# A change to a kernel

A Trainium2 kernel in raw Bass. Each change is traced through the code before it is run; then its result is given, and at the end why.

## The inputs

From the reference program:

~~~python
kernel_name = 'mk_seq_preln_d1_jaxref_r8_0cb931'
~~~

The reference program's inputs, by name, type and shape:

~~~text
L0_attn_x: float32 [4, 512, 128]
L0_attn_W_B: float32 [128, 128]
L0_attn_b_B: float32 [128]
L0_attn_W_C: float32 [128, 128]
L0_attn_b_C: float32 [128]
L0_attn_W_dt1: float32 [128, 32]
L0_attn_b_dt1: float32 [32]
L0_attn_W_dt2: float32 [32, 128]
L0_attn_b_dt2: float32 [128]
L0_attn_omega_base: float32 [128]
L0_attn_D: float32 [128]
L0_attn_W_out: float32 [128, 128]
L0_attn_b_out: float32 [128]
L0_ffn_Wr: float32 [8, 128]
L0_ffn_W1: float32 [8, 512, 128]
L0_ffn_W2: float32 [8, 128, 512]
L0_ffn_W3: float32 [8, 512, 128]
~~~

## The kernel

This version passes the check below. Parts that the changes do not touch are left out, as marked.

~~~python
from contextlib import ExitStack
import math
import numpy as np
import concourse.bass as bass
from concourse import mybir
P = 128
F32 = mybir.dt.float32
F32R = mybir.dt.float32r
BF16 = mybir.dt.bfloat16
I32 = mybir.dt.int32
U32 = mybir.dt.uint32
ALU = mybir.AluOpType
ACT = mybir.ActivationFunctionType
AX = mybir.AxisListType
BATCH, SEQ, DIM = 4, 512, 128
TOKENS = BATCH * SEQ
NT = TOKENS // P
TB = SEQ // P
EXPERTS, FF = 8, 512
# ... lines 20 to 31 stand in the diff
        def sb(name, shape, dt=F32):
            return ctx.enter_context(nc.sbuf_tensor(name, shape, dt))
        def sem(name):
            return ctx.enter_context(nc.semaphore(name))
        bank = [ctx.enter_context(nc.psum_tensor(f"bank{i}", [P, 512], F32)) for i in range(8)]
        wB, wC, wO = sb("wB", [P, DIM]), sb("wC", [P, DIM]), sb("wO", [P, DIM])
        wd1t, wd2, bd1 = sb("wd1t", [32, DIM]), sb("wd2", [32, DIM]), sb("bd1", [32, 1])
        wdt, bdt = sb("wdt", [P, DIM]), sb("bdt", [P, 1])
        wR = sb("wR", [P, EXPERTS])
        w_e0 = sb("w_e0", [P, 3 * FF])
# ... lines 42 to 58 stand in the diff
        xnT = sb("xnT", [P, TOKENS])
        one = sb("one", [P, SEQ])
        x2 = xt
        xn2 = sb("xn2", [P, TB, DIM])
# ... lines 63 to 85 stand in the diff
        HELD = 5
        with ExitStack() as early:
            def eb(name, shape, dt=F32):
                return early.enter_context(nc.sbuf_tensor(name, shape, dt))
            eb("held", [P, HELD * SPLIT])
            r_pos = eb("r_pos", [P, TOKENS])
            r_log = eb("r_log", [P, TOKENS])
            r_abs, cum, kph, tph = (eb(n, [P, SEQ]) for n in ("r_abs", "cum", "kph", "tph"))
            names = ("nf", "naf", "sn", "cs", "cc", "csn", "mr", "mi", "ret")
            nf, naf, sn, cs, cc, csn, mr, mi, ret = (eb(n, [P, SEQ]) for n in names)
            cont = eb("cont", [P, TOKENS])
            CmT = eb("CmT", [P, TOKENS])
        wx = sb("wx", [P, NE, 2, 3 * FF], F32R)
        xs = sb("xs", [P, 2, ROW])
        xh, xl = sb("xh", [P, 2, P], F32R), sb("xl", [P, 2, P], F32R)
        hN = sb("hN", [P, 2, FF])
        hh, hl = sb("hh", [P, 2, FF], F32R), sb("hl", [P, 2, FF], F32R)
        ys = sb("ys", [P, TILES * DIM])
        s_xb = [sem(f"s_x{b}") for b in range(BATCH)]
# ... lines 105 to 124 stand in the diff
        xs_T, xh_ready, xl_ready, hh_ready, dgate, dh1_mm, dh_mm, dsil, dh, dh_T, hl_ready, dy_mm, dy, dtok = (
            sem(n) for n in ("xs_T", "xh_ready", "xl_ready", "hh_ready", "dgate", "dh1_mm", "dh_mm", "dsil", "dh", "dh_T", "hl_ready", "dy_mm", "dy", "dtok"))
        s_out = sem("s_out")
        def batch(t, b):
            return t[:, bass.ds(b * SEQ, SEQ)]
        def tiles(t, b):
            return t[:, bass.ds(b * TB, TB), :]
        def hold(eng):
            eng.wait_ge(c_id, 1)
        scr_tiles = scratch.rearrange("(t p) c -> t p c", p=P)
        block = ctx.enter_context(nc.Block())
        @block.sync
        def _(sp):
            for b in range(BATCH):
                sp.dma_start(xt[:, b * TB:(b + 1) * TB, :],
                             x[b * SEQ:(b + 1) * SEQ, :].rearrange("(j p) d -> p j d", p=P)).then_inc(s_xb[b], 16)
            sp.dma_start(row[:], rows.partition_broadcast(P)).then_inc(s_v, 16)
            sp.wait_ge(s_w, 16 * 8)
            sp.dma_start(w_e0[:], w_ff[:, 0:3 * FF]).then_inc(s_e0, 16)
            def load_expert(e):
                sp.dma_start(stage[:, (e - 1) % 2, :], w_ff[:, e * 3 * FF:(e + 1) * 3 * FF]).then_inc(s_st[(e - 1) % 2], 16)
# ... lines 146 to 160 stand in the diff
            with sp.Fori(1, TILES // 2) as i:
                for q in range(2):
                    t = 2 * i + q
                    sp.wait_ge(xs_T, t - 1)
                    sp.wait_ge(dgate, t - 1)
                    sp.wait_ge(dtok, t - 1)
                    load_tile(t, q)
        @block.gpsimd
        def _(pool):
            pool.memset(ident[:], 0.0).then_inc(c_ones, 1)
            pool.memset(ones_bf[:], 1.0).then_inc(c_ones, 1)
            pool.memset(minus_half[:], -0.5).then_inc(c_ones, 1)
            pool.memset(one[:], 1.0).then_inc(c_ones, 1)
            pool.wait_ge(c_ones, 4)
            pool.affine_select(out=ident[:], in_=ident[:], compare_op=ALU.not_equal, fill=1.0, base=0,
                               pattern=[[-1, P]], channel_multiplier=1).then_inc(c_id, 1)
            pool.affine_select(out=tri[:], in_=ones_bf[:], compare_op=ALU.is_ge, fill=0.0, base=-1,
                               pattern=[[1, P]], channel_multiplier=-1).then_inc(c_pool, 1)
            pool.memset(half_pi[:], math.pi / 2).then_inc(c_pool, 1)
            pool.memset(zrow[:], 0.0).then_inc(zeros_set, 1)
            pool.wait_ge(ln1_var, 1)
# ... lines 182 to 196 stand in the diff
                for q in range(2):
                    b = 2 * i + q
                    pool.tensor_tensor(xnD[:, q, :, :], tiles(xn, b), row[:, 0:1, :].to_broadcast([P, TB, DIM]), ALU.mult).then_inc(pstep, 1)
                    flat = tiles(xt, b)
                    pool.tensor_tensor(flat, flat, row[:, 1:2, :].to_broadcast([P, TB, DIM]), ALU.add).then_inc(pstep, 1)
                    pool.wait_ge(pstep, 2 * b + 2)
                    pool.tensor_tensor(spare[:], minus_half[:, 0:1], minus_half[:, 0:1], ALU.mult)
                    pool.tensor_tensor(flat, flat, xnD[:, q, :, :], ALU.add).then_inc(base_done, 1)
            def low_parts(e):
# ... lines 206 to 223 stand in the diff
                pool.wait_ge(dy, t + 1)
                pool.indirect_dma_start(out, bass.IndirectOffsetOnAxis(ytok[:, t:t + 1], 0),
                                        ys[:, t * DIM:(t + 1) * DIM], None, bounds_check=TOKENS - 1,
                                        oob_is_err=False, compute_op=ALU.add).then_inc(s_out, 16)
            pool.wait_ge(s_out, 16 * TILES)
        @block.scalar
        def _(act):
# ... lines 231 to 264 left out
            def phase(b, first=False):
                act.wait_ge(nf_done, b + 1)
                if not first:
                    act.wait_ge(ret_done, b)
                act.activation(naf[:], nf[:], ACT.Abs).then_inc(naf_done, 1)
                act.activation(sn[:], nf[:], ACT.Sin, scale=-TWO_PI).then_inc(sin_done, 1)
                act.wait_ge(naf_done, b + 1)
                act.activation(cs[:], naf[:], ACT.Sin, scale=-TWO_PI, bias=half_pi[:, 0:1]).then_inc(cos_done, 1)
            def high_parts(e):
                q = (e - 1) % 2
                act.wait_ge(s_st[q], 16 * ((e + 1) // 2))
                act.activation(wx[:, e - 1, 0, :], stage[:, q, :], ACT.Copy).then_inc(w_hi, 1)
            def keep_norm(b, first=False):
                hold(act)
                act.wait_ge(xn2_done, b + 1)
                act.activation(tiles(pay, b)[:, :, 0:DIM], xn2[:], ACT.Copy).then_inc(pay_done, 1)
                hold(act)
                act.wait_ge(xn2_T, b + 1)
                act.activation(batch(xn2T, b), bank[5][:], ACT.Copy).then_inc(xn2T_ready, 1)
                if not first:
                    act.wait_ge(lg_mm, b)
                act.activation(xn2S[:], bank[5][:], ACT.Copy).then_inc(xn2S_ready, 1)
            def silu0(b, k, first=False):
                act.wait_ge(h_mm, KF * b + k + 1)
                if not first or k >= 2:
                    act.wait_ge(h_done, KF * b + k - 1)
                act.activation(sil[:, k % 2, :], bank[2 * (k % 2)][:], ACT.Silu).then_inc(sil_done, 1)
            def keep_y0(b):
# ... lines 293 to 327 stand in the diff
                act.wait_ge(s_xs[q], 16 * (i + 1))
                if not first:
                    act.wait_ge(dh_mm, t - 1)
                act.activation(xh[:, q, :], bank[5][:, 0:P], ACT.Copy).then_inc(xh_ready, 1)
                act.activation(gt[:, bass.ds(t, 1)], xs[:, q, DIM:DIM + 1], ACT.Copy).then_inc(dgate, 1)
# ... lines 333 to 373 left out
        def _(pe):
            mm = pe.matmul
# ... lines 376 to 381 left out
            def turn(b, first=False):
# ... lines 383 to 385 left out
                for j in range(TB):
                    last = pe.transpose(bank[4 * (b % 2)][:, j * P:(j + 1) * P], xn[:, b * TB + j, :], ident[:])
# ... lines 388 to 405 left out
            def out_proj(b, first=False):
                pe.wait_ge(ret_done, b + 1)
                if not first:
                    pe.wait_ge(x2_done, b)
                for j in range(TB):
                    last = mm(bank[4][:, j * DIM:(j + 1) * DIM], ret[:, j * P:(j + 1) * P], wO[:], start=True, stop=True)
                last.then_inc(y_mm, 1)
            def turn2(b, first=False):
                pe.wait_ge(xn2_done, b + 1)
                if not first:
                    pe.wait_ge(xn2S_ready, b)
                for j in range(TB):
                    last = pe.transpose(bank[5][:, j * P:(j + 1) * P], xn2[:, j, :], ident[:])
                last.then_inc(xn2_T, 1)
# ... lines 420 to 426 stand in the diff
            def hidden0(b, k, first=False):
                if not first or k >= 2:
                    pe.wait_ge(h_done, KF * b + k - 1)
                pair = 2 * (k % 2)
                mm(bank[pair][:], w_e0[:, k * P:(k + 1) * P], batch(xn2T, b), start=True, stop=True)
                mm(bank[pair + 1][:], w_e0[:, FF + k * P:FF + (k + 1) * P], batch(xn2T, b), start=True, stop=True).then_inc(h_mm, 1)
            def down0(b, first=False):
                pe.wait_ge(h_done, KF * (b + 1))
                if not first:
                    pe.wait_ge(y0_done, b)
                for j in range(TB):
                    for k in range(KF):
# ... lines 439 to 453 stand in the diff
            pe.wait_ge(s_e0, 16)
# ... lines 455 to 470 stand in the diff
            def turn_x(t, q, i, first=False):
                pe.wait_ge(s_xs[q], 16 * (i + 1))
                if not first:
                    pe.wait_ge(xl_ready, t)
                pe.transpose(bank[5][:, 0:P], xs[:, q, 0:DIM], ident[:]).then_inc(xs_T, 1)
            PARTS = ((0, 0), (1, 0), (0, 1))
            def weights(e, part, at, n):
                return wx[:, bass.ds(e, 1), part, at:at + n].rearrange("p o n -> p (o n)")
            def up(bk, m, e, t, q):
                for n, (low, part) in enumerate(PARTS):
                    last = mm(bank[bk][:], (xh, xl)[low][:, q, :], weights(e, part, m * FF, FF), start=(n == 0), stop=(n == 2))
# ... lines 482 to 484 left out
            def turn_h(t, q, first=False):
# ... lines 486 to 488 left out
                for k in range(KF):
                    last = pe.transpose(bank[4 + 2 * q][:, k * P:(k + 1) * P], hN[:, q, k * P:(k + 1) * P], ident[:])
                last.then_inc(dh_T, 1)
            def down(t, q, first=False):
# ... lines 493 to 497 left out
                for k in range(KF):
                    for low, part in PARTS:
                        last = mm(bank[7][:, 0:DIM], (hh, hl)[low][:, q, k * P:(k + 1) * P],
# ... lines 501 to 527 left out
            t = TILES - 1
            tile_step(t, 1, 0, more=False)
# ... lines 530 to 534 left out
        def _(dve):
            count = [0]
            def link(ins):
# ... lines 538 to 566 stand in the diff
                dve.wait_ge(abs_done, b + 1)
                dve.tensor_scalar(batch(r_pos, b), bank[1][:], bdt[:, 0:1], 0.0, ALU.add, ALU.max).then_inc(pos_done, 1)
                dve.wait_ge(b_mm, b + 1)
                dve.scalar_tensor_tensor(out=batch(cont, b), in0=bank[2][:], scalar=vec[:, 0:1], in1=batch(xnT, b),
# ... lines 571 to 610 stand in the diff
                dve.wait_ge(y_mm, b + 1)
# ... lines 612 to 742 stand in the diff
                                  ALU.add).then_inc(dtok, 1)
            def low_x(t, q, first=False):
                dve.wait_ge(xh_ready, t + 1)
                if not first:
                    dve.wait_ge(dh_mm, t - 1)
                dve.tensor_tensor(xl[:, q, :], bank[5][:, 0:P], xh[:, q, :].bitcast(F32), ALU.subtract).then_inc(xl_ready, 1)
            def low_h(t, q, first=False):
# ... lines 750 to 752 left out
                dve.tensor_tensor(hl[:, q, :], bank[4 + 2 * q][:], hh[:, q, :].bitcast(F32), ALU.subtract).then_inc(hl_ready, 1)
# ... lines 754 to 783 left out
def kernel(**a):
# ... lines 785 to 789 left out
    put = {
# ... lines 791 to 800 left out
        "w_ff": np.stack([w1.transpose(2, 0, 1), w3.transpose(2, 0, 1),
                          w2.reshape(EXPERTS, DIM, KF, P).transpose(3, 0, 2, 1).reshape(P, EXPERTS, FF)],
                         axis=2).reshape(P, EXPERTS * 3 * FF),
    }
    nc = _bacc.Bacc("TRN2", target_bir_lowering=False, num_devices=1)
    arrays, args = {}, []
    for name, v in put.items():
        v = np.ascontiguousarray(v)
# ... lines 809 to 815 stand in the diff
~~~

## The check

Each version is built for the chip and then run in the instruction-level simulator with its race detector on. The run must end, and the outputs must be finite and agree with the reference within bounds. A version can fail by a data race, a semaphore race, a deadlock, NaN or inf, wrong values, a read of memory that it has not written, or a refusal by the build. The simulator fills memory that was never written with NaN and refuses most reads of bytes that still belong to an earlier tile. The race detector takes semaphore waits and drains, with what follows from them, as order. Queue order serves between TensorE's matmuls and transposes, except in the row-tile case below; on another engine it does not order a compute instruction's write after an earlier compute instruction's read, whatever the distance. It also counts as data races, when nothing orders them, two engines on one PSUM bank and 32-partition quadrant, reads included; two matmuls from different row tiles of one tiling mode into one bank and quadrant; and two Pool instructions in which different Q7 cores both read or both write the same 16 partitions, the cores being counted from each operand's start partition. A wait on an engine's compute instruction covers its earlier compute instructions. Most reads of SBUF or PSUM bytes last written under another tensor's name are refused, padding included.

## Change 1, to the kernel above

~~~diff
--- before.py
+++ after.py
@@ -20,12 +20,15 @@
 NE = EXPERTS - 1
 KF = FF // P
 TILES = (TOKENS + NE * (P - 1)) // P
-SLOTS = TILES * P
+REGION = NT
+TAIL = TILES - TOKENS // P
+SORTED = NE * REGION + TAIL
 ROW = DIM + 2
 TOKENS_OFF = 2 * TOKENS
 EPS = 1e-5
 SET_LN_EXP, SET_SILU_SIN = 6, 18
 MAGIC = 1.5 * 2.0 ** 23
+ZROWS = 2
 TWO_PI = 6.283185
 def build(nc, x, vecs, b_dt1, rows, w_b, w_c, w_dt1t, w_dt2, w_out, w_rt, w_ff, out, scratch):
     with ExitStack() as ctx:
@@ -42,17 +45,18 @@
         stage = sb("stage", [P, 2, 3 * FF])
         vec = sb("vec", [P, 4])
         turn = sb("turn", [P, 1])
+        RANKS_AT = TB * EXPERTS
         half_pi = sb("half_pi", [P, 1])
         row = sb("row", [P, 2, DIM])
         ident = sb("ident", [P, P])
         tri = sb("tri", [P, P], BF16)
         ones_bf = sb("ones_bf", [P, P], BF16)
-        zrow = sb("zrow", [P, ROW])
+        zrow = sb("zrow", [P, ZROWS * ROW])
         minus_half = sb("minus_half", [P, NT])
         xt = sb("xt", [P, NT, DIM])
         st = sb("st", [P, NT, 6])
-        mean, rstd, vpe = sb("mean", [P, NT]), sb("rstd", [P, NT]), sb("vpe", [P, NT])
-        t_a, t_b, t_c = sb("t_a", [P, NT]), sb("t_b", [P, NT]), sb("t_c", [P, NT])
+        mv = sb("mv", [P, NT, 2])
+        rstd, vpe = sb("rstd", [P, NT]), sb("vpe", [P, NT])
         xn = sb("xn", [P, NT, DIM])
         xnD = sb("xnD", [P, 2, TB, DIM])
         spare = sb("spare", [P, 1])
@@ -63,23 +67,26 @@
         xn2T = xn[:].rearrange("p j d -> p (j d)")
         xn2S = sb("xn2S", [P, SEQ])
         pay = sb("pay", [P, NT, ROW])
-        lg = sb("lg", [P, NT, EXPERTS])
         sil = sb("sil", [P, 2, FF])
         hT0 = sb("hT0", [P, KF, SEQ])
         y0 = xnT[:].rearrange("p (j d) -> p j d", d=DIM)
-        ex, eq, oh, pos3 = sb("ex", [P, NT, EXPERTS]), sb("eq", [P, NT, NE]), sb("oh", [P, NT, NE]), sb("pos3", [P, NT, NE])
-        oh_bf = sb("oh_bf", [P, NT, NE], BF16)
-        mx8, mx7, zs = sb("mx8", [P, NT]), sb("mx7", [P, NT]), sb("zs", [P, NT])
-        p0, pm, g0 = sb("p0", [P, NT]), sb("pm", [P, NT]), sb("g0", [P, NT])
-        eidx = sb("eidx", [P, NT, NE])
-        tok = sb("tok", [P, NT])
-        tot, carry, fresh = sb("tot", [P, NE, NT]), sb("carry", [P, NE, NT]), sb("fresh", [P, NE, NT])
-        cnt, ntile, tends, tbase = (sb(n, [P, NE]) for n in ("cnt", "ntile", "tends", "tbase"))
-        pos = sb("pos", [P, NT])
+        ex = sb("ex", [P, NT, EXPERTS + 1])
+        eq, pos3 = sb("eq", [P, TB, NE]), sb("pos3", [P, TB, NE])
+        oh = sb("oh", [P, NT, NE], BF16)
+        seen = sb("seen", [P, NE], BF16)
+        seen_b = sb("seen_b", [P, NE])
+        mx8, mx7, mn = sb("mx8", [P, TB]), sb("mx7", [P, TB]), sb("mn", [P, TB])
+        zs, pr, gs = sb("zs", [P, TB]), sb("pr", [P, TB, 2]), sb("gs", [P, TB])
+        g0 = sb("g0", [P, NT])
+        eidx = sb("eidx", [P, TB, NE])
+        starts, magic_starts = sb("starts", [P, NE]), sb("magic_starts", [P, NE])
+        ntile, spare_tiles, tends = (sb(n, [P, NE]) for n in ("ntile", "spare_tiles", "tends"))
+        pos = sb("pos", [P, TB])
         pos_i = sb("pos_i", [P, NT], I32)
         tno = sb("tno", [P, TILES, NE])
-        tcmp, texp = sb("tcmp", [P, TILES, NE]), sb("texp", [P, TILES])
+        tcmp, texp, tskip = sb("tcmp", [P, TILES, NE]), sb("texp", [P, TILES]), sb("tskip", [P, TILES])
         expert_of = sb("expert_of", [P, TILES], I32)
+        place_of = sb("place_of", [P, TILES], I32)
         gt = sb("gt", [P, TILES])
         ytok = sb("ytok", [P, TILES], I32)
         SPLIT = 2 * 3 * FF
@@ -105,20 +112,22 @@
         s_w, s_v, s_e0, s_zero, w_hi, w_lo = (sem(n) for n in ("s_w", "s_v", "s_e0", "s_zero", "w_hi", "w_lo"))
         s_st = [sem("s_st0"), sem("s_st1")]
         c_ones, c_id, c_pool, c_dve = sem("c_ones"), sem("c_id"), sem("c_pool"), sem("c_dve")
-        zeros_set = sem("zeros_set")
+        zeros_set, seen_set, tok_set = sem("zeros_set"), sem("seen_set"), sem("tok_set")
         wdt_mm, wdt_sb, bdt_sb = sem("wdt_mm"), sem("wdt_sb"), sem("bdt_sb")
         ln1_var, ln1_rstd, dstep = sem("ln1_var"), sem("ln1_rstd"), sem("dstep")
         xn_ready, xn_T, xnT_ready = sem("xn_ready"), sem("xn_T"), sem("xnT_ready")
         dt_mm, b_mm, c_mm = sem("dt_mm"), sem("b_mm"), sem("c_mm")
         pos_done, abs_done, exp_done, log_done = sem("pos_done"), sem("abs_done"), sem("exp_done"), sem("log_done")
         cont_done, cm_done, pstep, base_done = sem("cont_done"), sem("cm_done"), sem("pstep"), sem("base_done")
-        att, nf_done, naf_done, sin_done, cos_done = sem("att"), sem("nf_done"), sem("naf_done"), sem("sin_done"), sem("cos_done")
+        nf_done, naf_done, sin_done, cos_done = sem("nf_done"), sem("naf_done"), sem("sin_done"), sem("cos_done")
         ret_done, y_mm, x2_done = sem("ret_done"), sem("y_mm"), sem("x2_done")
         ln2_var, ln2_rstd, xn2_done = sem("ln2_var"), sem("ln2_rstd"), sem("xn2_done")
-        xn2S_ready, lnstep = sem("xn2S_ready"), sem("lnstep")
-        xn2_T, xn2T_ready, pay_done, lg_mm, lg_done = sem("xn2_T"), sem("xn2T_ready"), sem("pay_done"), sem("lg_mm"), sem("lg_done")
+        xn2S_ready = sem("xn2S_ready")
+        xn2_T, xn2T_ready, pay_done, lg_mm = sem("xn2_T"), sem("xn2T_ready"), sem("pay_done"), sem("lg_mm")
         h_mm, sil_done, h_done, y0_mm, y0_done = sem("h_mm"), sem("sil_done"), sem("h_done"), sem("y0_mm"), sem("y0_done")
-        rt, rt_exp, oh_done, rank_mm, pos_ready, experts_ready = (sem(n) for n in ("rt", "rt_exp", "oh_done", "rank_mm", "pos_ready", "experts_ready"))
+        rt_exp, oh_done, seen_done, rank_mm, rank_read, pos_ready = (
+            sem(n) for n in ("rt_exp", "oh_done", "seen_done", "rank_mm", "rank_read", "pos_ready"))
+        experts_ready, places_ready = sem("experts_ready"), sem("places_ready")
         z_ready, pay_gate, s_sort = sem("z_ready"), sem("pay_gate"), sem("s_sort")
         base_out, s_base = sem("base_out"), sem("s_base")
         s_xs = [sem("s_xs0"), sem("s_xs1")]
@@ -146,15 +155,17 @@
             load_expert(1)
             load_expert(2)
             sp.wait_ge(zeros_set, 1)
-            sp.dma_start(scratch.rearrange("(p t) c -> p t c", p=P),
-                         zrow[:].rearrange("p (o c) -> p o c", o=1).to_broadcast([P, TILES, ROW])).then_inc(s_zero, 16)
+            sp.dma_start(scratch.rearrange("(p t c) d -> p t (c d)", p=P, c=ZROWS),
+                         zrow[:].rearrange("p (o c) -> p o c", o=1).to_broadcast([P, SORTED // ZROWS, ZROWS * ROW])).then_inc(s_zero, 16)
             for e in range(3, EXPERTS):
                 sp.wait_ge(w_lo, e - 2)
                 load_expert(e)
             sp.wait_ge(base_out, BATCH)
             sp.dma_start(out.rearrange("(j p) d -> p j d", p=P), y0).then_inc(s_base, 16)
             def load_tile(t, q):
-                sp.dma_start(xs[:, q, :], scr_tiles[t]).then_inc(s_xs[q], 16)
+                place = sp.value_load(place_of[0:1, bass.ds(t, 1)], min_val=0, max_val=SORTED - 1)
+                sp.dma_start(xs[:, q, :], scr_tiles[bass.ds(place, 1)].rearrange("o p c -> (o p) c")).then_inc(s_xs[q], 16)
+            sp.wait_ge(places_ready, 1)
             sp.wait_ge(s_sort, 16 * NT)
             for t in range(2):
                 load_tile(t, t)
@@ -182,15 +193,17 @@
             for b in range(BATCH):
                 of = slice(b * TB, (b + 1) * TB)
                 pool.tensor_tensor(rstd[:, of], vpe[:, of], minus_half[:, of], ALU.pow).then_inc(ln1_rstd, 1)
-            pool.iota(eidx[:], pattern=[[0, NT], [1, NE]], base=0, channel_multiplier=0,
+            pool.iota(eidx[:], pattern=[[0, TB], [1, NE]], base=0, channel_multiplier=0,
                       allow_small_or_imprecise_dtypes=True).then_inc(c_pool, 1)
-            pool.iota(tok[:], pattern=[[P, NT]], base=-TOKENS_OFF, channel_multiplier=1,
+            pool.iota(starts[:], pattern=[[REGION, NE]], base=0, channel_multiplier=0,
                       allow_small_or_imprecise_dtypes=True).then_inc(c_pool, 1)
             pool.iota(tno[:], pattern=[[1, TILES], [0, NE]], base=0, channel_multiplier=0,
                       allow_small_or_imprecise_dtypes=True).then_inc(c_pool, 1)
-            pool.memset(fresh[:], 1.0).then_inc(c_pool, 1)
-            pool.wait_ge(c_pool, 6)
-            pool.memset(fresh[:, :, 0:1], 0.0).then_inc(c_pool, 1)
+            pool.iota(pay[:, :, DIM + 1:DIM + 2], pattern=[[P, NT], [0, 1]], base=-TOKENS_OFF, channel_multiplier=1,
+                      allow_small_or_imprecise_dtypes=True).then_inc(tok_set, 1)
+            pool.wait_ge(c_pool, 5)
+            pool.tensor_copy(seen[:], starts[:]).then_inc(seen_set, 1)
+            pool.tensor_scalar(magic_starts[:], starts[:], MAGIC, None, ALU.add).then_inc(seen_set, 1)
             pool.wait_ge(s_v, 16)
             pool.wait_ge(xn_ready, BATCH)
             with pool.Fori(0, BATCH // 2) as i:
@@ -206,18 +219,26 @@
                 pool.wait_ge(w_hi, e)
                 pool.tensor_tensor(wx[:, e - 1, 1, :], stage[:, (e - 1) % 2, :],
                                    wx[:, e - 1, 0, :].bitcast(F32), ALU.subtract).then_inc(w_lo, 1)
-            for b, experts in enumerate(((1, 2), (), (3, 4), (5, 6, 7))):
+            def sort_rows(b):
+                pool.wait_ge(pay_gate, b + 1)
+                pool.wait_ge(pay_done, b + 1)
+                pool.wait_ge(pos_ready, b + 1)
+                for j in range(b * TB, (b + 1) * TB):
+                    pool.indirect_dma_start(scratch, bass.IndirectOffsetOnAxis(pos_i[:, j:j + 1], 0),
+                                            pay[:, j, :], None).then_inc(s_sort, 16)
+            low_parts(1)
+            for b, experts in enumerate(((2, 3), (4,), (5,), (6,))):
                 pool.wait_ge(ln2_var, b + 1)
                 pool.tensor_tensor(rstd[:, 0:TB], vpe[:, 0:TB], minus_half[:, 0:TB], ALU.pow).then_inc(ln2_rstd, 1)
+                if b == 1:
+                    pool.wait_ge(tok_set, 1)
+                    pool.wait_ge(s_zero, 16)
+                if b:
+                    sort_rows(b - 1)
                 for e in experts:
                     low_parts(e)
-            pool.wait_ge(pay_gate, 2)
-            pool.wait_ge(pay_done, BATCH)
-            pool.wait_ge(pos_ready, 1)
-            pool.wait_ge(s_zero, 16)
-            for j in range(NT):
-                pool.indirect_dma_start(scratch, bass.IndirectOffsetOnAxis(pos_i[:, j:j + 1], 0),
-                                        pay[:, j, :], None).then_inc(s_sort, 16)
+            sort_rows(BATCH - 1)
+            low_parts(7)
             pool.wait_ge(s_base, 16)
             for t in range(TILES):
                 pool.wait_ge(dtok, t + 1)
@@ -293,35 +314,32 @@
                 hold(act)
                 act.wait_ge(y0_mm, b + 1)
                 act.activation(tiles(y0, b), bank[7][:].rearrange("p (j d) -> p j d", j=TB), ACT.Copy).then_inc(y0_done, 1)
+            def exponentials(b):
+                act.wait_ge(z_ready, b + 1)
+                act.activation(tiles(ex, b), tiles(ex, b), ACT.Exp).then_inc(rt_exp, 1)
             act.wait_ge(c_pool, 2)
-            def steady(b, first=False, last=False):
-                silu0(b - 1, 0, first)
-                silu0(b - 1, 1, first)
-                keep_norm(b)
-                if not last:
-                    phase(b + 1)
-                silu0(b - 1, 2, first)
-                silu0(b - 1, 3, first)
-                keep_y0(b - 1)
             phase(0, True)
+            high_parts(1)
             phase(1)
-            high_parts(1)
             high_parts(2)
             keep_norm(0, True)
-            steady(1, first=True)
+            exponentials(0)
             high_parts(3)
-            high_parts(4)
-            for b in range(2, BATCH - 1):
-                steady(b)
-                high_parts(5)
-            high_parts(6)
-            steady(BATCH - 1, last=True)
-            high_parts(7)
-            act.wait_ge(z_ready, 1)
-            act.activation(ex[:], ex[:], ACT.Exp).then_inc(rt_exp, 1)
+            for b in range(1, BATCH):
+                if b + 1 < BATCH:
+                    phase(b + 1)
+                silu0(b - 1, 0, b == 1)
+                silu0(b - 1, 1, b == 1)
+                keep_norm(b)
+                silu0(b - 1, 2, b == 1)
+                silu0(b - 1, 3, b == 1)
+                exponentials(b)
+                keep_y0(b - 1)
+                high_parts(b + 3)
             for k in range(KF):
                 silu0(BATCH - 1, k)
             keep_y0(BATCH - 1)
+            high_parts(7)
             def turn_x(t, q, i, first=False):
                 hold(act)
                 act.wait_ge(xs_T, t + 1)
@@ -420,7 +438,8 @@
             def logits(b, first=False):
                 pe.wait_ge(xn2S_ready, b + 1)
                 if not first:
-                    pe.wait_ge(lg_done, b)
+                    pe.wait_ge(z_ready, b)
+                    pe.wait_ge(rank_read, b)
                 for j in range(TB):
                     last = mm(bank[6][:, j * EXPERTS:(j + 1) * EXPERTS], xn2S[:, j * P:(j + 1) * P], wR[:], start=True, stop=True)
                 last.then_inc(lg_mm, 1)
@@ -439,15 +458,26 @@
                         last = mm(bank[7][:, j * DIM:(j + 1) * DIM], hT0[:, k, j * P:(j + 1) * P],
                                   w_e0[:, 2 * FF + k * DIM:2 * FF + (k + 1) * DIM], start=(k == 0), stop=(k == KF - 1))
                 last.then_inc(y0_mm, 1)
-            def steady(b, first=False):
-                out_proj(b)
-                hidden0(b - 1, 0, first)
-                hidden0(b - 1, 1, first)
-                turn2(b)
-                hidden0(b - 1, 2, first)
-                logits(b)
-                hidden0(b - 1, 3, first)
-                down0(b - 1, first)
+            def ranks(b):
+                pe.wait_ge(oh_done, b + 1)
+                pe.wait_ge(z_ready, b + 1)
+                if b:
+                    pe.wait_ge(seen_done, b)
+                else:
+                    pe.wait_ge(seen_set, 1)
+                at = RANKS_AT
+                past = seen[:].rearrange("p (o e) -> p o e", o=1).to_broadcast([P, TB, NE])
+                mm(bank[6][:, at:at + TB * NE], tri[:], tiles(oh, b), start=True, stop=False)
+                mm(bank[6][:, at:at + TB * NE], ones_bf[:], past, start=False, stop=False)
+                for j in range(TB - 1):
+                    after = oh[:, b * TB + j:b * TB + j + 1, :].to_broadcast([P, TB - 1 - j, NE])
+                    last = mm(bank[6][:, at + (j + 1) * NE:at + TB * NE], ones_bf[:], after, start=False, stop=(j == TB - 2))
+                if b == BATCH - 1:
+                    at += TB * NE
+                    mm(bank[6][:, at:at + NE], ones_bf[:], seen[:], start=True, stop=False)
+                    for j in range(TB):
+                        last = mm(bank[6][:, at:at + NE], ones_bf[:], oh[:, b * TB + j, :], start=False, stop=(j == TB - 1))
+                last.then_inc(rank_mm, 1)
             out_proj(0, True)
             turn2(0, True)
             logits(0, True)
@@ -455,16 +485,19 @@
             pe.wait_ge(pos_done, BATCH)
             pe.wait_ge(cont_done, BATCH)
             pe.wait_ge(cm_done, BATCH)
-            steady(1, True)
-            with pe.Fori(2, BATCH) as b:
-                steady(b)
+            for b in range(1, BATCH):
+                out_proj(b)
+                hidden0(b - 1, 0, b == 1)
+                ranks(b - 1)
+                hidden0(b - 1, 1, b == 1)
+                turn2(b)
+                hidden0(b - 1, 2, b == 1)
+                logits(b)
+                hidden0(b - 1, 3, b == 1)
+                down0(b - 1, b == 1)
             hidden0(BATCH - 1, 0)
+            ranks(BATCH - 1)
             hidden0(BATCH - 1, 1)
-            pe.wait_ge(oh_done, 1)
-            pe.wait_ge(lg_done, BATCH)
-            flat = oh_bf[:].rearrange("p j e -> p (j e)")
-            mm(bank[6][:, 0:NT * NE], tri[:], flat, start=True, stop=True)
-            mm(bank[6][:, NT * NE:2 * NT * NE], ones_bf[:], flat, start=True, stop=True).then_inc(rank_mm, 1)
             hidden0(BATCH - 1, 2)
             hidden0(BATCH - 1, 3)
             down0(BATCH - 1)
@@ -538,29 +571,24 @@
                 count[0] += 1
                 ins.then_inc(dstep, 1)
                 dve.wait_ge(dstep, count[0])
-            def statistics(n, step):
-                half = [st[:, 0:n, c:c + 1].rearrange("p n o -> p (n o)") for c in (1, 2, 4, 5)]
-                step(dve.tensor_tensor(t_a[:, 0:n], half[0], half[2], ALU.add))
-                step(dve.tensor_tensor(t_b[:, 0:n], half[0], half[2], ALU.subtract))
-                step(dve.tensor_tensor(t_c[:, 0:n], half[1], half[3], ALU.add))
-                step(dve.tensor_tensor(t_b[:, 0:n], t_b[:, 0:n], t_b[:, 0:n], ALU.mult))
-                step(dve.tensor_scalar(mean[:, 0:n], t_a[:, 0:n], 0.5, None, ALU.mult))
-                step(dve.tensor_scalar(t_c[:, 0:n], t_c[:, 0:n], 1.0 / DIM, EPS, ALU.mult, ALU.add))
-                return dve.scalar_tensor_tensor(out=vpe[:, 0:n], in0=t_b[:, 0:n], scalar=0.25, in1=t_c[:, 0:n],
-                                                op0=ALU.mult, op1=ALU.add)
+            def statistics(n):
+                for j in range(n):
+                    last = dve.bn_aggr(mv[:, j, :], st[:, j, :])
+                link(last)
+                return dve.tensor_scalar(vpe[:, 0:n], mv[:, 0:n, 1:2].rearrange("p n o -> p (n o)"), EPS, None, ALU.add)
             for b in range(BATCH):
                 dve.wait_ge(s_xb[b], 16)
                 for j in range(b * TB, (b + 1) * TB):
                     last = dve.bn_stats(st[:, j:j + 1, :], xt[:, j:j + 1, :])
             link(last)
-            statistics(NT, link).then_inc(ln1_var, 1)
+            statistics(NT).then_inc(ln1_var, 1)
             dve.wait_ge(wdt_sb, 1)
             dve.tensor_tensor(bdt[:], bank[1][:, DIM:DIM + 1], vec[:, 2:3], ALU.add).then_inc(bdt_sb, 1)
             dve.tensor_scalar(turn[:], vec[:, 3:4], 1.0 / (2.0 * math.pi), None, ALU.mult).then_inc(c_dve, 1)
             def normalise(b):
                 dve.wait_ge(ln1_rstd, b + 1)
                 for j in range(b * TB, (b + 1) * TB):
-                    last = dve.tensor_scalar(xn[:, j, :], xt[:, j, :], mean[:, j:j + 1], rstd[:, j:j + 1],
+                    last = dve.tensor_scalar(xn[:, j, :], xt[:, j, :], mv[:, j, 0:1], rstd[:, j:j + 1],
                                              ALU.subtract, ALU.mult)
                 last.then_inc(xn_ready, 1)
             def contents(b):
@@ -571,40 +599,30 @@
                                          op0=ALU.add, op1=ALU.mult).then_inc(cont_done, 1)
             for b in range(BATCH):
                 normalise(b)
-            def steps(sem, b, per):
-                n = [0]
-                def step(ins):
-                    n[0] += 1
-                    assert n[0] <= per
-                    ins.then_inc(sem, 1)
-                    dve.wait_ge(sem, per * b + n[0])
-                return step
-            def att_steps(b):
-                return steps(att, b, 9)
-            def phases(b, step, first=False):
+            def phases(b):
                 dve.wait_ge(log_done, b + 1)
-                step(dve.tensor_tensor_scan(cum[:], batch(r_pos, b), batch(r_log, b), 0.0, ALU.add, ALU.add))
+                link(dve.tensor_tensor_scan(cum[:], batch(r_pos, b), batch(r_log, b), 0.0, ALU.add, ALU.add))
                 dve.tensor_scalar(tph[:], cum[:], turn[:, 0:1], None, ALU.mult)
-                step(dve.tensor_scalar(kph[:], cum[:], turn[:, 0:1], MAGIC, ALU.mult, ALU.add))
-                if not first:
+                link(dve.tensor_scalar(kph[:], cum[:], turn[:, 0:1], MAGIC, ALU.mult, ALU.add))
+                if b:
                     dve.wait_ge(sin_done, b)
                     dve.wait_ge(naf_done, b)
                 dve.scalar_tensor_tensor(out=nf[:], in0=kph[:], scalar=MAGIC, in1=tph[:],
                                          op0=ALU.subtract, op1=ALU.subtract).then_inc(nf_done, 1)
-            def memory_sin(b, step):
+            def memory_sin(b):
                 dve.wait_ge(sin_done, b + 1)
-                step(dve.tensor_tensor(csn[:], batch(cont, b), sn[:], ALU.mult))
-                step(dve.tensor_tensor_scan(mi[:], one[:], csn[:], 0.0, ALU.mult, ALU.add))
-            def memory_cos(b, step):
+                link(dve.tensor_tensor(csn[:], batch(cont, b), sn[:], ALU.mult))
+                link(dve.tensor_tensor_scan(mi[:], one[:], csn[:], 0.0, ALU.mult, ALU.add))
+            def memory_cos(b):
                 dve.wait_ge(cos_done, b + 1)
-                step(dve.tensor_tensor(cc[:], batch(cont, b), cs[:], ALU.mult))
-                step(dve.tensor_tensor_scan(mr[:], one[:], cc[:], 0.0, ALU.mult, ALU.add))
-            def retrieve(b, step, first=False):
-                step(dve.tensor_tensor(csn[:], mi[:], sn[:], ALU.mult))
-                step(dve.tensor_tensor(cc[:], mr[:], cs[:], ALU.mult))
-                step(dve.tensor_tensor(mr[:], cc[:], csn[:], ALU.add))
+                link(dve.tensor_tensor(cc[:], batch(cont, b), cs[:], ALU.mult))
+                link(dve.tensor_tensor_scan(mr[:], one[:], cc[:], 0.0, ALU.mult, ALU.add))
+            def retrieve(b):
+                link(dve.tensor_tensor(csn[:], mi[:], sn[:], ALU.mult))
+                link(dve.tensor_tensor(cc[:], mr[:], cs[:], ALU.mult))
+                link(dve.tensor_tensor(mr[:], cc[:], csn[:], ALU.add))
                 dve.wait_ge(cm_done, b + 1)
-                if not first:
+                if b:
                     dve.wait_ge(y_mm, b)
                 dve.tensor_tensor(ret[:], mr[:], batch(CmT, b), ALU.mult).then_inc(ret_done, 1)
             def residual(b):
@@ -612,131 +630,133 @@
                 dve.wait_ge(base_done, b + 1)
                 dve.tensor_tensor(tiles(x2, b), bank[4][:].rearrange("p (j d) -> p j d", j=TB), tiles(xt, b),
                                   ALU.add).then_inc(x2_done, 1)
-                hold(dve)
                 dve.wait_ge(x2_done, b + 1)
                 for j in range(TB):
-                    last = dve.bn_stats(st[:, j:j + 1, :], x2[:, bass.ds(b * TB + j, 1), :])
-                step = steps(lnstep, b, 7)
-                step(last)
-                statistics(TB, step).then_inc(ln2_var, 1)
-            def normalise2(b, first=False):
+                    last = dve.bn_stats(st[:, j:j + 1, :], x2[:, b * TB + j:b * TB + j + 1, :])
+                link(last)
+                statistics(TB).then_inc(ln2_var, 1)
+            def normalise2(b):
                 dve.wait_ge(ln2_rstd, b + 1)
-                if not first:
+                if b:
                     dve.wait_ge(xn2_T, b)
                     dve.wait_ge(pay_done, b)
                 for j in range(TB):
-                    at = bass.ds(b * TB + j, 1)
-                    last = dve.tensor_scalar(xn2[:, j, :], x2[:, at, :].rearrange("p o d -> p (o d)"), mean[:, j:j + 1],
-                                             rstd[:, j:j + 1], ALU.subtract, ALU.mult)
+                    last = dve.tensor_scalar(xn2[:, j, :], x2[:, b * TB + j, :], mv[:, j, 0:1], rstd[:, j:j + 1],
+                                             ALU.subtract, ALU.mult)
                 last.then_inc(xn2_done, 1)
-            def keep_logits(b):
+            def over(t, n):
+                return t[:].rearrange("p (j o) -> p j o", o=1).to_broadcast([P, TB, n])
+            def choose(b):
                 dve.wait_ge(lg_mm, b + 1)
-                dve.tensor_copy(tiles(lg, b), bank[6][:, 0:TB * EXPERTS].rearrange("p (j e) -> p j e", j=TB)).then_inc(lg_done, 1)
-            def hidden0(b, k, first=False):
+                lg = bank[6][:, 0:TB * EXPERTS].rearrange("p (j e) -> p j e", j=TB)
+                chosen = lg[:, :, 1:EXPERTS]
+                link(dve.tensor_reduce(mx7[:], chosen, AX.X, ALU.max))
+                dve.tensor_tensor(mx8[:], lg[:, :, 0:1].rearrange("p j o -> p (j o)"), mx7[:], ALU.max)
+                link(dve.tensor_tensor(eq[:], chosen, over(mx7, NE), ALU.is_equal))
+                dve.tensor_tensor(tiles(ex, b)[:, :, EXPERTS:EXPERTS + 1].rearrange("p j o -> p (j o)"), mx7[:], mx8[:], ALU.subtract)
+                link(dve.scalar_tensor_tensor(out=eq[:], in0=eq[:], scalar=-16.0, in1=eidx[:], op0=ALU.mult, op1=ALU.add))
+                dve.tensor_tensor(tiles(ex, b)[:, :, 0:EXPERTS], lg, over(mx8, EXPERTS), ALU.subtract).then_inc(z_ready, 1)
+                link(dve.tensor_reduce(mn[:], eq[:], AX.X, ALU.min))
+                dve.tensor_tensor(tiles(oh, b), eq[:], over(mn, NE), ALU.is_equal).then_inc(oh_done, 1)
+            def positions(b):
+                dve.wait_ge(rank_mm, b + 1)
+                rank = bank[6][:, RANKS_AT:RANKS_AT + TB * NE].rearrange("p (j e) -> p j e", j=TB)
+                dve.tensor_tensor(pos3[:], rank, tiles(oh, b), ALU.mult).then_inc(rank_read, 1)
+                dve.wait_ge(rank_read, b + 1)
+                link(dve.tensor_reduce(pos[:], pos3[:], AX.X, ALU.add))
+                dve.tensor_copy(pos_i[:, b * TB:(b + 1) * TB], pos[:]).then_inc(pos_ready, 1)
+            def count_seen(b):
+                link(dve.tensor_reduce(seen_b[:], tiles(oh, b).rearrange("p j e -> p e j"), AX.X, ALU.add))
+                dve.tensor_tensor(seen[:], seen[:], seen_b[:], ALU.add).then_inc(seen_done, 1)
+            def gates(b):
+                dve.wait_ge(rt_exp, b + 1)
+                exb = tiles(ex, b)
+                link(dve.tensor_reduce(zs[:], exb[:, :, 0:EXPERTS], AX.X, ALU.add))
+                link(dve.reciprocal(zs[:], zs[:]))
+                for n, c in enumerate((0, EXPERTS)):
+                    last = dve.tensor_tensor(pr[:, :, n:n + 1], exb[:, :, c:c + 1], over(zs, 1), ALU.mult)
+                link(last)
+                two = [pr[:, :, n:n + 1].rearrange("p j o -> p (j o)") for n in range(2)]
+                link(dve.tensor_tensor(gs[:], two[0], two[1], ALU.add))
+                link(dve.tensor_scalar(gs[:], gs[:], 1e-9, None, ALU.max))
+                link(dve.reciprocal(gs[:], gs[:]))
+                dve.tensor_tensor(tiles(pay, b)[:, :, DIM:DIM + 1].rearrange("p j o -> p (j o)"), two[1], gs[:],
+                                  ALU.mult).then_inc(pay_gate, 1)
+                link(dve.tensor_tensor(g0[:, b * TB:(b + 1) * TB], two[0], gs[:], ALU.mult))
+            def hidden0(b, k):
                 dve.wait_ge(sil_done, KF * b + k + 1)
-                if not first and k == 0:
+                if b and k == 0:
                     dve.wait_ge(y0_mm, b)
                 dve.tensor_tensor(hT0[:, k, :], sil[:, k % 2, :], bank[2 * (k % 2) + 1][:], ALU.mult).then_inc(h_done, 1)
-            def steady(b, first=False, last=False):
-                step = att_steps(b + 1)
-                residual(b)
-                hidden0(b - 1, 0, first)
-                normalise2(b)
-                if not last:
-                    phases(b + 1, step)
-                hidden0(b - 1, 1, first)
-                if not last:
-                    memory_sin(b + 1, step)
-                hidden0(b - 1, 2, first)
-                if not last:
-                    memory_cos(b + 1, step)
-                hidden0(b - 1, 3, first)
-                if not last:
-                    retrieve(b + 1, step)
-                keep_logits(b)
+            def add_expert0(b):
+                dve.wait_ge(y0_done, b + 1)
+                for j in range(b * TB, (b + 1) * TB):
+                    last = dve.scalar_tensor_tensor(out=y0[:, j, :], in0=y0[:, j, :], scalar=g0[:, j:j + 1], in1=x2[:, j, :],
+                                                    op0=ALU.mult, op1=ALU.add)
+                last.then_inc(base_out, 1)
             dve.wait_ge(c_dve, 1)
             dve.wait_ge(c_ones, 4)
             contents(0)
             contents(1)
-            step = att_steps(0)
-            phases(0, step, True)
+            phases(0)
             contents(2)
             contents(3)
-            memory_sin(0, step)
-            memory_cos(0, step)
-            retrieve(0, step, True)
-            step = att_steps(1)
-            phases(1, step)
+            memory_sin(0)
+            memory_cos(0)
+            retrieve(0)
+            dve.wait_ge(c_pool, 5)
+            dve.wait_ge(seen_set, 2)
+            phases(1)
             residual(0)
-            normalise2(0, True)
-            memory_sin(1, step)
-            memory_cos(1, step)
-            retrieve(1, step)
-            keep_logits(0)
-            steady(1, first=True)
-            with dve.Fori(2, BATCH - 1) as b:
-                steady(b)
-            steady(BATCH - 1, last=True)
-            def over(t, n):
-                return t[:].rearrange("p (j o) -> p j o", o=1).to_broadcast([P, NT, n])
-            dve.wait_ge(lg_done, BATCH)
-            dve.wait_ge(c_pool, 7)
-            chosen = lg[:, :, 1:EXPERTS]
-            dve.tensor_reduce(mx8[:], lg[:], AX.X, ALU.max)
-            link(dve.tensor_reduce(mx7[:], chosen, AX.X, ALU.max))
-            dve.tensor_tensor(ex[:], lg[:], over(mx8, EXPERTS), ALU.subtract).then_inc(z_ready, 1)
-            link(dve.tensor_tensor(eq[:], chosen, over(mx7, NE), ALU.is_equal))
-            link(dve.scalar_tensor_tensor(out=eq[:], in0=eq[:], scalar=-16.0, in1=eidx[:], op0=ALU.mult, op1=ALU.add))
-            link(dve.tensor_reduce(zs[:], eq[:], AX.X, ALU.min))
-            link(dve.tensor_tensor(oh[:], eq[:], over(zs, NE), ALU.is_equal))
-            dve.tensor_copy(oh_bf[:], oh[:]).then_inc(oh_done, 1)
-            hidden0(BATCH - 1, 0)
-            dve.wait_ge(rank_mm, 1)
-            nn = NT * NE
-            ranks = bank[6][:, 0:nn].rearrange("p (j e) -> p j e", e=NE)
-            link(dve.tensor_copy(tot[:], bank[6][:, nn:2 * nn].rearrange("p (j e) -> p e j", e=NE)))
-            flat = [t[:].rearrange("p e j -> p (e j)") for t in (carry, fresh, tot)]
-            link(dve.tensor_tensor_scan(flat[0], flat[1], flat[2], 0.0, ALU.mult, ALU.add))
-            link(dve.tensor_tensor(carry[:], carry[:], tot[:], ALU.subtract))
-            link(dve.tensor_reduce(cnt[:], tot[:], AX.X, ALU.add))
-            link(dve.tensor_scalar(ntile[:], cnt[:], 1.0 / P, (P - 1.0) / P - 0.5 + 0.5 / P, ALU.mult, ALU.add))
+            normalise2(0)
+            memory_sin(1)
+            memory_cos(1)
+            choose(0)
+            retrieve(1)
+            for b in range(1, BATCH):
+                more = b + 1 < BATCH
+                if more:
+                    phases(b + 1)
+                residual(b)
+                gates(b - 1)
+                hidden0(b - 1, 0)
+                normalise2(b)
+                positions(b - 1)
+                count_seen(b - 1)
+                if more:
+                    memory_sin(b + 1)
+                hidden0(b - 1, 1)
+                if more:
+                    memory_cos(b + 1)
+                hidden0(b - 1, 2)
+                if more:
+                    retrieve(b + 1)
+                choose(b)
+                hidden0(b - 1, 3)
+            b = BATCH - 1
+            positions(b)
+            at = RANKS_AT + TB * NE
+            link(dve.tensor_scalar(ntile[:], bank[6][:, at:at + NE], 1.0 / P, (P - 1.0) / P - 0.5 + 0.5 / P, ALU.mult, ALU.add))
             link(dve.tensor_scalar(ntile[:], ntile[:], MAGIC, None, ALU.add))
-            link(dve.tensor_scalar(ntile[:], ntile[:], MAGIC, None, ALU.subtract))
+            link(dve.tensor_tensor(ntile[:], ntile[:], magic_starts[:], ALU.subtract))
+            gates(b)
             link(dve.tensor_tensor_scan(tends[:], one[:, 0:NE], ntile[:], 0.0, ALU.mult, ALU.add))
-            link(dve.tensor_tensor(tbase[:], tends[:], ntile[:], ALU.subtract))
-            link(dve.tensor_tensor(pos3[:], ranks, carry[:].rearrange("p e j -> p j e"), ALU.add))
-            base = tbase[:].rearrange("p (o e) -> p o e", o=1).to_broadcast([P, NT, NE])
-            link(dve.scalar_tensor_tensor(out=pos3[:], in0=base, scalar=float(P), in1=pos3[:], op0=ALU.mult, op1=ALU.add))
-            link(dve.tensor_tensor(pos3[:], pos3[:], oh[:], ALU.mult))
-            link(dve.tensor_reduce(pos[:], pos3[:], AX.X, ALU.add))
-            dve.tensor_copy(pos_i[:], pos[:]).then_inc(pos_ready, 1)
-            dve.wait_ge(rt_exp, 1)
-            link(dve.tensor_reduce(zs[:], ex[:], AX.X, ALU.add))
-            link(dve.reciprocal(zs[:], zs[:]))
-            link(dve.tensor_reduce(pm[:], ex[:, :, 1:EXPERTS], AX.X, ALU.max))
-            link(dve.tensor_tensor(pm[:], pm[:], zs[:], ALU.mult))
-            link(dve.tensor_tensor(p0[:], ex[:, :, 0:1].rearrange("p j o -> p (j o)"), zs[:], ALU.mult))
-            link(dve.tensor_tensor(zs[:], p0[:], pm[:], ALU.add))
-            link(dve.tensor_scalar(zs[:], zs[:], 1e-9, None, ALU.max))
-            link(dve.reciprocal(zs[:], zs[:]))
-            dve.wait_ge(pay_done, BATCH)
-            dve.tensor_tensor(pay[:, :, DIM:DIM + 1].rearrange("p j o -> p (j o)"), pm[:], zs[:], ALU.mult).then_inc(pay_gate, 1)
-            dve.tensor_copy(pay[:, :, DIM + 1:DIM + 2].rearrange("p j o -> p (j o)"), tok[:]).then_inc(pay_gate, 1)
-            link(dve.tensor_tensor(g0[:], p0[:], zs[:], ALU.mult))
-            ends = tends[:].rearrange("p (o e) -> p o e", o=1).to_broadcast([P, TILES, NE])
+            ends, skips = (t[:].rearrange("p (o e) -> p o e", o=1).to_broadcast([P, TILES, NE]) for t in (tends, spare_tiles))
+            dve.tensor_scalar(spare_tiles[:], ntile[:], -1.0, float(REGION), ALU.mult, ALU.add)
             link(dve.tensor_tensor(tcmp[:], tno[:], ends, ALU.is_ge))
             link(dve.tensor_reduce(texp[:], tcmp[:], AX.X, ALU.add))
             dve.tensor_scalar(expert_of[:], texp[:], NE - 1.0, None, ALU.min).then_inc(experts_ready, 1)
-            for k in range(1, KF):
-                hidden0(BATCH - 1, k)
-            dve.wait_ge(y0_done, BATCH)
-            with dve.Fori(0, BATCH) as b:
-                for j in range(TB):
-                    at = bass.ds(b * TB + j, 1)
-                    row_of = [t[:, at, :].rearrange("p o d -> p (o d)") for t in (y0, x2)]
-                    last = dve.scalar_tensor_tensor(out=row_of[0], in0=row_of[0], scalar=g0[:, at], in1=row_of[1],
-                                                    op0=ALU.mult, op1=ALU.add)
-                last.then_inc(base_out, 1)
+            link(dve.tensor_tensor(tcmp[:], tcmp[:], skips, ALU.mult))
+            link(dve.tensor_reduce(tskip[:], tcmp[:], AX.X, ALU.add))
+            dve.tensor_tensor(place_of[:], tskip[:], tno[:, :, 0:1].rearrange("p t o -> p (t o)"), ALU.add).then_inc(places_ready, 1)
+            hidden0(b, 0)
+            hidden0(b, 1)
+            add_expert0(0)
+            hidden0(b, 2)
+            add_expert0(1)
+            hidden0(b, 3)
+            add_expert0(2)
+            add_expert0(3)
             def token(t, q, i):
                 dve.wait_ge(s_xs[q], 16 * (i + 1))
                 dve.tensor_scalar(ytok[:, bass.ds(t, 1)], xs[:, q, DIM + 1:DIM + 2], float(TOKENS_OFF), None,
@@ -809,7 +829,7 @@
         arrays[name + "_in"] = v
         args.append(nc.dram_tensor(name + "_in", v.shape, mybir.dt.from_np(v.dtype), kind="ExternalInput").ap())
     out = nc.dram_tensor("out_0", [TOKENS, DIM], F32, kind="ExternalOutput").ap()
-    scratch = nc.dram_tensor("sorted_rows", [SLOTS, ROW], F32, kind="Internal").ap()
+    scratch = nc.dram_tensor("sorted_rows", [SORTED * P, ROW], F32, kind="Internal").ap()
     build(nc, *args, out, scratch)
     r = _run(nc, [arrays], core_ids=[0])
     return r.results[0]["out_0"].reshape(_OUT)
~~~

### Trace

1. Hunks in order.
- Constants: SLOTS goes; REGION=16, TAIL, SORTED, ZROWS=2 come.
- Buffers: zrow doubles; mean, t_a..t_c become mv; routing buffers become per-batch; oh is BF16; seen, starts, magic_starts, place_of are new.
- Semaphores: seen_set, tok_set, seen_done, rank_read, places_ready come; att, lnstep, lg_done, rt go.
- SP: zero fill of the larger scratch; tile loads through a place register.
- Pool: new iotas, seen, magic_starts; sorting per batch; low_parts reordered.
- ACT: exp per batch, high_parts moved.
- PE: ranks(b) in bank 6 columns 32:60, totals in 60:67; loop unrolled.
- DVE: bn_aggr, choose, positions, count_seen, gates, placement, add_expert0.
- scratch has SORTED*P rows.

2. Sizes. TILES=(2048+889)//128=22, TAIL=6, SORTED=7*16+6=118. The zero view "(p t c) d" with p=128, c=2 gives t=59, and SORTED//ZROWS=59; the last dim is 260 on both sides. Every row is zeroed. SBUF use falls: tot, carry, fresh, lg and the t_* tiles outweigh 520 more bytes of zrow.

3. Are positions right? starts is 16e, and `seen` is its BF16 copy. ones_bf times seen sums 128 partitions to 2048e. count_seen adds at most 4 per partition per batch, so the largest value is 96+12, exact in BF16. tri gives the rank in a tile; each `after` product adds tile j to tiles j+1..3. Result: 2048e + global rank, below 2048(e+1). Bounds hold.

4. Bank 6 bits. In ranks the first matmul has start=True over 32:60, and the rest accumulate on 32:60, 39:60, 46:60, 53:60. The last batch opens a second group at 60:67 with start=True, which clears bits across the bank but not data, as the Trainium skill's PSUM page states; the ranks group is finished by then. Columns 32:53 never see a stop=True, but that page gives last_mm no observable effect on hardware. Contiguous 28-element outputs take [4,7] moving operands, the second with a zero step: the counts match at 28, 28, 21, 14, 7. The Trainium skill does not say that the two views need equal rank.

5. Bank 6 between engines. ranks(b) waits `z_ready` b+1, set by the last instruction of choose(b) reading lg. logits(b) waits `z_ready` b and `rank_read` b; the latter is on the only rank read of positions(b-1). positions waits `rank_mm`. The ntile read in the last batch precedes places_ready, which gates the loads and hence any expert transpose into bank 6. No overlap remains.

6. Is seen overwritten while PE reads it? count_seen(b) follows positions(b), which waited rank_mm b+1. ranks(b) waits seen_done b. The first version comes from Pool, with seen_set 1 for PE and seen_set 2 for DVE. starts is complete before the copy: c_pool counts tri, half_pi, eidx, starts, tno =5, and Pool waits 5.

7. DVE chains. In choose, mx8 is not linked, but the following link on eq covers it before mx8 is read. The ex column 8 write precedes the z_ready instruction, so ACT may read all nine columns. eq becomes idx-16 where maximal; its min is unique. oh is read in positions behind rank_mm, which PE raised after oh_done. In phases, kph's link covers tph. mv is rewritten in residual(b) after normalise2(b-1) read it; memory_sin, choose or retrieve links lie between. pos is read by the unlinked pos_i copy, but count_seen and later links precede the next write.

8. The removed `dve.wait_ge(pay_done, BATCH)`: can gates race ACT on pay? gates writes column 128, ACT columns 0:128. Besides, rt_exp b+1 comes after keep_norm(b) on ACT, so even whole rows are ordered. The Pool iota into column 129 precedes ln2_rstd 1, on which xn2_done and pay writing depend. sort_rows waits pay_gate, pay_done, pos_ready, and tok_set and s_zero once. Closed.

9. ntile. Totals are 2048e+count. Scaling gives 16e+count/128+0.49609375; adding MAGIC rounds to an integer; subtracting MAGIC+16e leaves the tile count. Count 0 gives 0, 1 gives 1, 128 gives 1, 129 gives 2. All values fit FP32 exactly.

10. Placement. For tile t, place = t + sum of (16-ntile) over finished experts, which is 16e plus the local index. Past the end: t-total+112; total is at least 16, so the largest is 21-16+112=117, the last zeroed block. spare_tiles is unlinked, but the link on tcmp covers it. tcmp is overwritten only after its texp reduce is linked. SP waits places_ready before value_load. Zero rows give token 4096, beyond TOKENS-1, hence skipped.

11. Deadlock, first trip. DVE choose(0) needs lg_mm 1, from PE logits(0), from ACT keep_norm(0); exponentials(0) then runs. Pool low_parts(3) needs ACT high_parts(3), behind exponentials(0), which choose(0) feeds; SP load 3 needs w_lo 1, issued before the Pool loop. In b=1, DVE residual(1) needs y_mm 2, already reachable; gates(0), hidden0(0,0), normalise2(1), positions(0) follow. PE logits(1) needs rank_read 1, given before DVE waits for sil_done 3. PE hidden0(0,3) needs h_done 2; DVE choose(1) needs lg_mm 2, issued before it. ACT exponentials(1) needs z_ready 2, before DVE's hidden0(0,3). No cycle.

12. Middle and last trips. Pool at b=2 needs low_parts(4), so high_parts(4), after keep_y0(0), which needs h_done 4; DVE gives that before gates(1). Last: ranks(3) needs seen_done 3 and oh_done 4, both given in the loop. low_parts(7) needs high_parts(7), after keep_y0(3), fed by hidden0(3,*) on DVE; add_expert0 calls wait only for y0 of earlier batches until the end.

13. Reused bytes. held is five experts; r_pos, r_log and r_abs..tph total 6144 floats, exactly experts 6 and 7. high_parts(6) comes after z_ready 4, hence after DVE phases(3). low_parts(6) follows w_hi 6. xs overlays nf: places_ready follows rt_exp 4, hence ACT phase(3). Ordered.

14. Statistics. bn_aggr supplies mean and variance from the six-value records; vpe adds EPS, which is the old formula. The scalar mv[:, j, 0:1] is a [P,1] operand. The removed `hold(dve)` waited only for ident, which DVE does not read. Each DVE operation has at most one PSUM input. The seen_b reduction writes FP32.

15. Weighing. No race, cycle or wrong index was found. The riskiest new access is the shared use of bank 6 by logits and ranks, closed by `pe.wait_ge(rank_read, b)` with `pe.wait_ge(z_ready, b)`. What remains uncertain is the builder's view of stepped moving operands and of the dynamic scratch read. The forecast is that the version will pass.

Verdict before the run: it passes the check (chance of passing: 77 in 100).

### Result

The version passed the check.

## Why change 1 passed

A near version failed with a data race:

~~~text
PsumBankConflict: PSUM bank conflict (core 0): DVE READ(bank6) and the earlier PE WRITE(bank6) both use PSUM bank 6, partitions 0-31, and nothing orders them: the earlier instruction is PE instruction #177 and engine DVE is only synchronized with PE instructions through #172.
Prior Instruction I-1042 :  PE Matmult out=[dt.float32@bank6_set+60:[[512, 128], [1, 7]]] in=[dt.bfloat16@oh_set+105:[[112, 128], [1, 7]], dt.bfloat16@ones_bf_set:[[128, 128], [1, 128]]] start_tensor_calc=False stop_tensor_calc=True tile_size=(128, 128) tile_position=(0, 0)  update:S[count_mm]++1
[cut]
~~~

From that version to this one:

~~~diff
--- before.py
+++ after.py
@@ -128,5 +128,5 @@
         rt_exp, oh_done, seen_done, rank_mm, rank_read, pos_ready = (
             sem(n) for n in ("rt_exp", "oh_done", "seen_done", "rank_mm", "rank_read", "pos_ready"))
-        count_mm, experts_ready, places_ready = sem("count_mm"), sem("experts_ready"), sem("places_ready")
+        experts_ready, places_ready = sem("experts_ready"), sem("places_ready")
         z_ready, pay_gate, s_sort = sem("z_ready"), sem("pay_gate"), sem("s_sort")
         base_out, s_base = sem("base_out"), sem("s_base")
@@ -473,5 +473,4 @@
                     after = oh[:, b * TB + j:b * TB + j + 1, :].to_broadcast([P, TB - 1 - j, NE])
                     last = mm(bank[6][:, at + (j + 1) * NE:at + TB * NE], ones_bf[:], after, start=False, stop=(j == TB - 2))
-                last.then_inc(rank_mm, 1)
                 if b == BATCH - 1:
                     at += TB * NE
@@ -479,5 +478,5 @@
                     for j in range(TB):
                         last = mm(bank[6][:, at:at + NE], ones_bf[:], oh[:, b * TB + j, :], start=False, stop=(j == TB - 1))
-                    last.then_inc(count_mm, 1)
+                last.then_inc(rank_mm, 1)
             out_proj(0, True)
             turn2(0, True)
@@ -737,5 +736,4 @@
             b = BATCH - 1
             positions(b)
-            dve.wait_ge(count_mm, 1)
             at = RANKS_AT + TB * NE
             link(dve.tensor_scalar(ntile[:], bank[6][:, at:at + NE], 1.0 / P, (P - 1.0) / P - 0.5 + 0.5 / P, ALU.mult, ALU.add))
~~~

The tight spot is the last trip of `ranks`. With `b == BATCH - 1`, PE writes ranks to bank 6 columns 32:60, then five more matmuls write totals to columns 60:67. DVE `positions(3)` reads only 32:60, but the columns do not matter. The Trainium skill's PSUM page puts two engines on one bank and 32-partition quadrant in collision even at disjoint columns, and the check counts the same.

Here the single `last.then_inc(rank_mm, 1)` stands after the `if`, so in the last batch it sits on the final totals matmul. `dve.wait_ge(rank_mm, b + 1)` in `positions` then covers both groups, and also the later `ntile` read.

The near version incremented `rank_mm` before the `if` and put `count_mm` on the totals. Its message names PE #177, the `bank6_set+60` write that updates `count_mm`, while DVE is ordered only through #172. The gap of five equals the one `seen` matmul plus `TB` = 4 `oh` matmuls. `dve.wait_ge(count_mm, 1)` came after `positions(b)`, too late for its read. The message does not print the DVE instruction; it is likely the `pos3` multiply. The values that the near version would give on a chip are not run.

The trace in hindsight. The forecast was right. Step 5 comes closest to deciding it: it cites "positions waits rank_mm", and step 4 has "the ranks group is finished by then". Neither says that in the last batch `rank_mm` sits behind the totals matmuls, nor asks whether those writes meet the rank read at columns 32:60. Step 15 names logits against ranks instead, so the near version's hazard was closed only implicitly. 

The pass settles step 15's open doubts for build and simulator: the stepped moving operands are accepted, and the dynamic scratch read works. Step 4's doubt about views of unequal rank is settled likewise. Step 14's equality of `bn_aggr` with the old formula rested on the operation's meaning; the result agrees.

To carry over. When a second matmul group is added to a PSUM bank that another engine reads, check that the reader's wait covers the last matmul of every group then issued to that bank and quadrant, even when the columns it reads belong to the first group alone.
